# A change to a kernel

A Trainium2 kernel in raw Bass. Each change is traced through the code before it is run; then its result is given, and at the end why.

## The inputs

From the reference program:

~~~python
kernel_name = 'mk_gnn_ffn_d1_gnn_r8_e6b54f'
_drawn_inputs = setup_inputs
def setup_inputs(seed: int=0):
    np.random.seed(seed)
    _w = jnp.asarray
    def _rec_inputs():
        import jax
        import jax.numpy as jnp
        _gk = jax.random.key(seed)
        x = -0.0006008 + 1.001 * jax.random.normal(jax.random.fold_in(_gk, 1), (6250, 256), jnp.float32)
        src = jax.random.randint(jax.random.fold_in(_gk, 2), (100000,), 0, 6250, jnp.int32)
        dst = jax.random.randint(jax.random.fold_in(_gk, 3), (100000,), 0, 6250, jnp.int32)
        _o = jnp.argsort(dst, stable=True)
        src = src[_o]
        dst = dst[_o]
        return (x, src, dst)
    x, src, dst = _rec_inputs()
    def _L0_gnn_setup():
        import jax, jax.numpy as jnp
        import numpy as np
        N_NODES = 1250
        N_EDGES = 40000
        D_IN = 256
        D_OUT = 256
        key = jax.random.key(seed)
        k1, k2, k3, k4 = jax.random.split(key, 4)
        x = jax.random.normal(k1, (N_NODES, D_IN), dtype=jnp.float32)
        edge_index = jax.random.randint(k2, (2, N_EDGES), 0, N_NODES, dtype=jnp.int64)
        weight = jax.random.normal(k3, (2 * D_IN, D_OUT), dtype=jnp.float32) / np.sqrt(2 * D_IN)
        bias = jax.random.normal(k4, (D_OUT,), dtype=jnp.float32)
        return {'x': x, 'edge_index': edge_index, 'weight': weight, 'bias': bias}
    _L0_gnn_all = _L0_gnn_setup()
    _L0_gnn_in = {k: v for k, v in _L0_gnn_all.items() if k in ('weight', 'bias')}
    del _L0_gnn_all
    def _L0_ffn_setup():
        import math
        import jax, jax.numpy as jnp
        import numpy as np
        CAPACITY_FACTOR = 1.25
        key = jax.random.key(seed)
        ks = jax.random.split(key, 5)
        B, L, D, F, E = (8, 1024, 256, 1024, 8)
        h = jax.random.normal(ks[0], (B, L, D), dtype=jnp.float32)
        gate_w = jax.random.normal(ks[1], (D, E), dtype=jnp.float32) * 0.02
        gate_b = jnp.zeros((E,), dtype=jnp.float32)
        w1 = jax.random.normal(ks[2], (E, D, F), dtype=jnp.float32) * (1.0 / math.sqrt(D))
        b1 = jnp.zeros((E, F), dtype=jnp.float32)
        w2 = jax.random.normal(ks[3], (E, F, D), dtype=jnp.float32) * (1.0 / math.sqrt(F))
        b2 = jnp.zeros((E, D), dtype=jnp.float32)
        return {'h': h, 'gate_w': gate_w, 'gate_b': gate_b, 'w1': w1, 'b1': b1, 'w2': w2, 'b2': b2}
    _L0_ffn_all = _L0_ffn_setup()
    _L0_ffn_in = {k: v for k, v in _L0_ffn_all.items() if k in ('gate_w', 'gate_b', 'w1', 'b1', 'w2', 'b2')}
    del _L0_ffn_all
    return {'x': x, 'src': src, 'dst': dst, 'L0_gnn_weight': _L0_gnn_in['weight'], 'L0_gnn_bias': _L0_gnn_in['bias'], 'L0_ffn_gate_w': _L0_ffn_in['gate_w'], 'L0_ffn_gate_b': _L0_ffn_in['gate_b'], 'L0_ffn_w1': _L0_ffn_in['w1'], 'L0_ffn_b1': _L0_ffn_in['b1'], 'L0_ffn_w2': _L0_ffn_in['w2'], 'L0_ffn_b2': _L0_ffn_in['b2']}
def setup_inputs(seed=0):
    import zlib
    import numpy as np
    out = dict(_drawn_inputs(seed))
    spreads = {'L0_ffn_gate_b': (0.0, 0.1), 'L0_ffn_b1': (0.0, 0.8), 'L0_ffn_b2': (0.0, 0.8)}
    factors = {}
    for name, (base, spread) in spreads.items():
        noise = np.random.default_rng([zlib.crc32(name.encode()), seed]).standard_normal(out[name].shape)
        drawn = base * np.exp(spread * noise) if base else spread * noise
        out[name] = jnp.asarray(drawn.astype(out[name].dtype))
    for name, factor in factors.items():
        out[name] = (out[name] * factor).astype(out[name].dtype)
    return out
~~~

## The kernel

This version passes the check below. Parts that the changes do not touch are left out, as marked.

~~~python
import numpy as np
import concourse.bass as bass
from concourse import mybir
from contextlib import ExitStack
FP32 = mybir.dt.float32
BF16 = mybir.dt.bfloat16
I32 = mybir.dt.int32
I16 = mybir.dt.int16
ALU = mybir.AluOpType
ACT = mybir.ActivationFunctionType
AX = mybir.AxisListType.X
P = 128
N = 6250
D = 256
E_EDGES = 100000
NB = -(-N // P)
LAST = N - (NB - 1) * P
TQ = 4
QE = TQ * P
QH = 98
NQ = 2 * QH
QS = 4
# ... lines 23 to 25 left out
GN = 32
GB = P // GN
# ... lines 28 to 31 left out
NG = NB // XG
EX = 8
# ... lines 34 to 38 left out
SLOTS = CH * P
# ... lines 40 to 42 left out
AW = D + 1
TRIPS = NQ // QS
# ... lines 45 to 55 left out
def gnn_moe_layer(nc, x, src, dst, gnn_w, gnn_b, gate_w, gate_b, w1, b1, w2, b2, out):
    ds = bass.ds
# ... lines 58 to 61 left out
    with ctx:
# ... lines 63 to 66 left out
        def sem(name):
            return ctx.enter_context(nc.semaphore(name))
        w1_sb = sb("w1_sb", [P, KD, EX * F], FP32)
        w2_sb = sb("w2_sb", [P, JF, EX * D], FP32)
        acc = sb("acc", [P, NB * AW], FP32)
        ring = sb("ring", [P, 2 * TQ, AW], FP32)
        dst_t = sb("dst_t", [P, NQ + 1, TQ], I16)
        src_t = sb("src_t", [P, NQ + 2, TQ], I16)
        idx = sb("idx", [P, QS * TQ], I32)
# ... lines 76 to 80 left out
        block0 = sb("block0", [P, NB], FP32)
        node_id = sb("node_id", [P, NB], FP32)
# ... lines 83 to 86 left out
        off1 = sb("off1", [P, NB], FP32)
        rstd1 = sb("rstd1", [P, NB], FP32)
# ... lines 89 to 93 left out
        qtab = sb("qtab", [1, NQ + 1, 2], I16)
        mask = sb("mask", [P, 2, GB], FP32)
# ... lines 96 to 148 left out
        qsf = carve(w2_flat, at + 10 * QE + 40, 2)
        vmax = carve(w2_flat, at + 10 * QE + 42, 1)[0:1, :]
        tabs = [carve(w2_flat, at + 10 * QE + 48 + i * 2 * TABW, 2 * TABW)[0:1, :] for i in range(4)]
        one_row = carve(w2_flat, at + 10 * QE + 48 + 8 * TABW, P)[0:1, :]
        ps_q = [pb(f"ps_q{i}", [P, 512]) for i in range(2)]
        ps_a = pb("ps_a", [P, 4, P])
        ps_b = pb("ps_b", [P, 512])
        ps_y = pb("ps_y", [P, 512])
        ps_h = pb("ps_h", [P, 512])
        ps_t = pb("ps_t", [P, JF, P])
        stage_clear = sem("stage_clear")
        stage_in = sem("stage_in")
        const_in = sem("const_in")
        b1_in = sem("b1_in")
        consts = sem("consts")
        pool_step = sem("pool_step")
        pool_turn = sem("pool_turn")
        sp_turn = sem("sp_turn")
        xin_in = [sem(f"xin_in{g}") for g in range(NG)]
        xin_rest = sem("xin_rest")
        var1_ready = sem("var1_ready")
        ln1_ready = sem("ln1_ready")
        rstd_ready = sem("rstd_ready")
        xn_dve = sem("xn_dve")
        acc_clear = sem("acc_clear")
        filler = sem("filler")
        xn_act = sem("xn_act")
        fill_out = sem("fill_out")
        tail_in = sem("tail_in")
        xn_out = sem("xn_out")
        stage_f = sem("stage_f")
        edges_t = sem("edges_t")
        edges_copied = sem("edges_copied")
        qblocks = sem("qblocks")
        qrow = sem("qrow")
        qbase = sem("qbase")
        dst_folded = sem("dst_folded")
        extra_idx = sem("extra_idx")
        extra_in = sem("extra_in")
        extra_sel = sem("extra_sel")
        extra_visit = sem("extra_visit")
        extra_added = sem("extra_added")
        qtab_ready = sem("qtab_ready")
        weights_in = sem("weights_in")
        idx_ready = sem("idx_ready")
# ... lines 194 to 199 stand in the diff
        valid_ready = sem("valid_ready")
        xb_in = sem("xb_in")
        xb_free = sem("xb_free")
        cat_ready = sem("cat_ready")
        cat_ps = sem("cat_ps")
        catt_ready = sem("catt_ready")
        z_ready = sem("z_ready")
        norm_ready = sem("norm_ready")
        x1_ready = sem("x1_ready")
        var2_ready = sem("var2_ready")
        stat2_ready = sem("stat2_ready")
        deg_ready = sem("deg_ready")
        ln2_ready = sem("ln2_ready")
        xl_ready = sem("xl_ready")
        xl_ps = sem("xl_ps")
        xlt_ready = sem("xlt_ready")
        logit_ps = sem("logit_ps")
        logit_ready = sem("logit_ready")
        exp_ready = sem("exp_ready")
        hot_ready = sem("hot_ready")
        count_ps = sem("count_ps")
        row_ready = sem("row_ready")
        x1_out = sem("x1_out")
        disp_out = sem("disp_out")
        code_ready = sem("code_ready")
        ends_ready = sem("ends_ready")
        xs_in = sem("xs_in")
        ys_in = sem("ys_in")
        bias_ready = sem("bias_ready")
        xc_ready = sem("xc_ready")
        xc_ps = sem("xc_ps")
        xct_ready = sem("xct_ready")
        hid_ps = sem("hid_ps")
        hid_ready = sem("hid_ready")
        hidt_ps = sem("hidt_ps")
        hidt_ready = sem("hidt_ready")
        y_ready = sem("y_ready")
        y_read = sem("y_read")
        res_ready = sem("res_ready")
        res_out = sem("res_out")
        res_kept = sem("res_kept")
        replay_in = [sem(f"replay_in{s}") for s in range(NRB)]
        replay_out = [sem(f"replay_out{s}") for s in range(NRB)]
        block = ctx.enter_context(nc.Block())
        def late_slot(t):
            return t - LATE
        @block.sync
        def _(sp):
            def load_x(g):
# ... lines 249 to 254 left out
                if g == NG - 1:
                    for lo, hi in ((0, LASTA), (LASTA, LAST)):
                        sp.dma_start(xin[g][lo:hi, (XG - 1) * D:XG * D], x[(NB - 1) * P + lo:(NB - 1) * P + hi, :]
                                     ).then_inc(xin_in[g], 16)
            def store_xn(g):
# ... lines 260 to 262 left out
                if g == NG - 1:
                    for lo, hi in ((0, LASTA), (LASTA, LAST)):
                        sp.dma_start(xn_d[(NB - 1) * P + lo:(NB - 1) * P + hi, :],
# ... lines 266 to 289 left out
            sp.sem_inc(sp_turn, 1)
# ... lines 291 to 301 left out
            blk, blk2 = sp.alloc_register("node_block"), sp.alloc_register("next_node_block")
            code = [sp.alloc_register(n) for n in ("chunk_row", "chunk_expert")]
            last, end, t_reg = (sp.alloc_register(n) for n in ("last_node_slot", "chunk_end", "slot"))
            def next_block(t, known):
                if known is None:
                    sp.load([blk2], ntab[0:1, ds(t, 1)])
                    return sp.snap(sp.snap(blk2, min_val=0, max_val=NB - 2) * P)
# ... lines 309 to 314 left out
            def load_xs(u):
                sp.sem_inc(sp_turn, 1)
                sp.load(code, ctab[0:1, ds(u, 1), :])
                sp.dma_start(xs[:, :], disp_d[ds(sp.snap(code[0], min_val=0, max_val=EX * SLOTS), P), :]
                             ).then_inc(xs_in, 16)
            def keep_result(u):
                sp.wait_ge(res_ready, u + 1)
                sp.sem_inc(sp_turn, 1)
                sp.dma_start(res_d[ds(u * P, P), :], ys[:, :]).then_inc(res_kept, 16)
            def load_ys(u, kept=False):
                sp.load(code, ctab[0:1, ds(u, 1), :])
                first = sp.snap(code[0], min_val=0, max_val=EX * SLOTS)
                e = sp.snap(code[1], min_val=0, max_val=EX - 1)
# ... lines 328 to 331 left out
                sp.dma_start(ys[:, :], disp_d[ds(first, P), :]).then_inc(ys_in, 16)
# ... lines 333 to 336 left out
            def next_rows_in(t, u, prev=True):
                sp.wait_ge(code_ready, u + 2)
                if prev:
                    sp.sem_inc(sp_turn, 1)
# ... lines 341 to 343 left out
            def trip(t, node=True, chunk=True, known=None, rows=P, next_known=None, next_rows=P, next_node=True,
# ... lines 345 to 349 left out
                if node:
                    if known is None:
                        sp.load([blk], ntab[0:1, ds(t, 1)])
                    b = sp.snap(sp.snap(blk, min_val=0, max_val=NB - 2) * P) if known is None else known * P
# ... lines 354 to 357 left out
                if chunk:
                    sp.wait_ge(xc_ready, u + 1)
                    sp.sem_inc(sp_turn, 1)
# ... lines 361 to 364 left out
            sp.sem_inc(sp_turn, 1)
# ... lines 366 to 368 left out
            with sp.Fori(0, EX - 1) as t:
                trip(t, chunk=False, weights=True)
                sp.wait_ge(disp_out, 16 * (t + 1))
                sp.sem_inc(sp_turn, 1)
# ... lines 373 to 377 left out
            with sp.Fori(0, PAIRS) as u:
# ... lines 379 to 383 left out
                sp.sem_inc(sp_turn, 1)
                next_rows_in(u * 2 + (C0 + 1), u)
            sp.load([last], ends[0:1, 0:1])
            sp.reg_mov(t_reg, TRIPS)
            with sp.While(lambda: sp.snap(t_reg) + 1 < sp.snap(last)):
                trip(sp.snap(t_reg, min_val=TRIPS, max_val=TABW - 4))
                sp.reg_add(t_reg, t_reg, 1)
            trip(sp.snap(t_reg, min_val=TRIPS, max_val=TABW - 4), next_known=NB - 1, next_rows=LAST)
            sp.reg_add(t_reg, t_reg, 1)
            trip(sp.snap(t_reg, min_val=TRIPS, max_val=TABW - 3), known=NB - 1, rows=LAST, next_node=False)
            sp.reg_add(t_reg, t_reg, 1)
            trip(sp.snap(t_reg, min_val=TRIPS, max_val=TABW - 2), node=False)
# ... lines 396 to 399 left out
            sp.sem_inc(sp_turn, 1)
            sp.load([end], ends[0:1, 1:2])
            with sp.While(lambda: sp.snap(t_reg) < sp.snap(end)):
                trip(sp.snap(t_reg, min_val=TRIPS, max_val=NSLOTS - 3), node=False, prev=False)
# ... lines 404 to 406 left out
            sp.sem_inc(sp_turn, 1)
        @block.gpsimd
        def _(pool):
# ... lines 410 to 422 left out
            pool.memset(ring[:, :, D:AW], 1.0).then_inc(pool_step, 1)
# ... lines 424 to 439 left out
            pool.memset(mask[:, 0, :], 1.0)
            pool.memset(mask[:, 1, :], 0.0).then_inc(pool_step, 1)
            pool.wait_ge(pool_step, 2)
            for g in range(1, GB):
                pool.memset(mask[0:g * GN, 0, g:g + 1], 0.0)
                pool.memset(mask[0:g * GN, 1, g:g + 1], 1.0)
            pool.iota(lane[:, :], [[1, P]], base=0, channel_multiplier=0, allow_small_or_imprecise_dtypes=True)
            pool.iota(block0[:, :], [[P, NB]], base=0, channel_multiplier=0, allow_small_or_imprecise_dtypes=True)
            pool.iota(node_id[:, :], [[P, NB]], base=0, channel_multiplier=1, allow_small_or_imprecise_dtypes=True)
# ... lines 449 to 463 left out
            for h in range(2):
# ... lines 465 to 470 left out
                pool.tensor_tensor(full, full, low, ALU.add).then_inc(dst_folded, 1)
            pool.wait_ge(xn_out, 16 * (NG + 2))
            last, end, t_reg = (pool.alloc_register(n) for n in ("last_node_slot", "chunk_end", "slot"))
            def extra_windows():
                v, v_end = (pool.alloc_register(m) for m in ("window", "window_end"))
                pool.wait_ge(qtab_ready, 1)
                pool.sem_inc(pool_turn, 1)
                pool.load([v_end], ends[0:1, 2:3])
                pool.reg_mov(v, 1)
                with pool.While(lambda: pool.snap(v) < pool.snap(v_end)):
                    with pool.Fori(0, NQ) as q:
                        pool.wait_ge(extra_idx, q + 1)
                        pool.sem_inc(pool_turn, 1)
# ... lines 484 to 487 left out
                    pool.reg_mov(v, v_end)
            extra_windows()
            def gather(t, k, j):
                if j == 0 and k % 2 == 0:
                    pool.wait_ge(idx_ready, t * 2 + (k // 2 + 1))
                pool.wait_ge(ring_free, (t * QS + k) * TQ + j + 1)
                pool.sem_inc(pool_turn, 1)
# ... lines 495 to 498 left out
            def dispatch(t, rows=P, fill=False):
                pool.wait_ge(x1_out, 16)
                if fill:
                    pool.sem_inc(pool_turn, 1)
                    pool.wait_ge(fill_out, 16 * (t + 1))
                    pool.sem_inc(pool_turn, 1)
                pool.wait_ge(row_ready, t + 1)
                pool.sem_inc(pool_turn, 1)
# ... lines 507 to 509 left out
            def results(t):
                pool.wait_ge(res_ready, late_slot(t) + 1)
                pool.sem_inc(pool_turn, 1)
# ... lines 513 to 520 left out
            def replay(r):
                s, use = r % NRB, r // NRB
                pool.wait_ge(replay_in[s], 16 * (use + 1))
                pool.sem_inc(pool_turn, 1)
# ... lines 525 to 527 left out
            def replays(part):
                for r in range(REPLAYS[part - 1] if part else 0, REPLAYS[part]):
# ... lines 530 to 541 left out
            with pool.Fori(0, EX) as t:
                for k in range(1, QS):
# ... lines 544 to 546 left out
            with pool.Fori(EX, TRIPS - 1) as t:
                for k in range(1, QS):
# ... lines 549 to 551 left out
            for k in range(1, QS):
                quad(TRIPS - 1, k)
            scatters(TRIPS - 1, chunk=False)
            pool.wait_ge(ring_free, 2 * TQ + NQ * TQ)
# ... lines 556 to 560 left out
            pool.reg_mov(t_reg, TRIPS)
            with pool.While(lambda: pool.snap(t_reg) + 1 < pool.snap(last)):
                scatters(pool.snap(t_reg))
                pool.reg_add(t_reg, t_reg, 1)
            for part, rows in ((1, P), (2, P), (3, LAST)):
                scatters(pool.snap(t_reg), rows=rows)
                pool.reg_add(t_reg, t_reg, 1)
                replays(part)
            pool.wait_ge(ends_ready, 1)
            pool.sem_inc(pool_turn, 1)
            pool.load([end], ends[0:1, 1:2])
            with pool.While(lambda: pool.snap(t_reg) < pool.snap(end)):
# ... lines 573 to 579 left out
        def _(act):
            def rsqrt_start(to, of, tmp, plus=0.0):
                act.activation(tmp, of, ACT.Ln, bias=plus)
                act.drain()
                return act.activation(to, tmp, ACT.Exp, scale=-0.5)
            act.preload_act_table_set("natural_log_exp_and_others")
            act.wait_ge(consts, 1)
            def rstd_start(first, groups):
                lo, hi = first * XG, (first + groups) * XG
                act.wait_ge(var1_ready, first + groups)
# ... lines 590 to 592 left out
            for m, to in enumerate((src_t, dst_t)):
                for h, ps in enumerate((ps_a, ps_t)):
                    act.wait_ge(edges_t, 2 * m + h + 1)
                    act.activation(to[:, h * QH:(h + 1) * QH, :].rearrange("p q j -> p j q"),
# ... lines 597 to 608 left out
            def gather_rows(t, half):
                act.activation(idx[:, half * 2 * TQ:(half + 1) * 2 * TQ].rearrange("p (q j) -> p q j", j=TQ),
                               src_t[:, ds(t * QS + half * 2, 2), :], ACT.Copy).then_inc(idx_ready, 1)
            def extra_windows():
                v, v_end = (act.alloc_register(m) for m in ("window", "window_end"))
                act.wait_ge(qtab_ready, 1)
                act.load([v_end], ends[0:1, 2:3])
                act.reg_mov(v, 1)
                with act.While(lambda: act.snap(v) < act.snap(v_end)):
                    with act.Fori(0, NQ) as q:
# ... lines 619 to 621 left out
                    act.wait_ge(extra_added, NQ + 1)
                    act.reg_mov(v, v_end)
# ... lines 624 to 626 left out
            blk = act.alloc_register("node_block")
            code = [act.alloc_register(n) for n in ("chunk_row", "chunk_expert")]
            last, end, t_reg = (act.alloc_register(n) for n in ("last_node_slot", "chunk_end", "slot"))
            def prepare_node(t, known=None):
                if known is None:
                    act.load([blk], ntab[0:1, ds(t, 1)])
                    known = act.snap(blk, min_val=0, max_val=NB - 2)
# ... lines 634 to 637 left out
                act.activation(cat[:, D:2 * D], acc[:, ds(known * AW, D)], ACT.Identity, scale=sm[:, 21:22]
                               ).then_inc(cat_ready, 1)
            def late_trip(t, node=True, prev=True, next_node=True, next_known=None):
# ... lines 641 to 652 left out
                e = act.snap(code[1], min_val=0, max_val=EX - 1)
# ... lines 654 to 660 left out
                hidden(c, 1, ps_q[0])
# ... lines 662 to 711 left out
            def trip(t, up=None, next_known=None):
# ... lines 713 to 715 left out
                if up is not None:
# ... lines 717 to 719 left out
                    e = act.snap(code[1], min_val=0, max_val=EX - 1)
# ... lines 721 to 728 left out
                act.wait_ge(ring_free, (t * QS + 2) * TQ + 2 * TQ)
# ... lines 730 to 747 left out
            act.reg_mov(t_reg, TRIPS)
            with act.While(lambda: act.snap(t_reg) + 1 < act.snap(last)):
                late_trip(act.snap(t_reg, min_val=TRIPS, max_val=TABW - 4))
                act.reg_add(t_reg, t_reg, 1)
            late_trip(act.snap(t_reg, min_val=TRIPS, max_val=TABW - 3), next_known=NB - 1)
            act.reg_add(t_reg, t_reg, 1)
            late_trip(act.snap(t_reg, min_val=TRIPS, max_val=TABW - 2), next_node=False)
            act.reg_add(t_reg, t_reg, 1)
            late_trip(act.snap(t_reg, min_val=TRIPS, max_val=TABW - 1), node=False)
# ... lines 757 to 759 left out
            with act.While(lambda: act.snap(t_reg) < act.snap(end)):
                late_trip(act.snap(t_reg, min_val=TRIPS, max_val=NSLOTS - 1), node=False, prev=False)
# ... lines 762 to 764 left out
        def _(pe):
            pe.sem_inc(ring_free, 2 * TQ)
            pe.sem_inc(xl_ps, 1)
            pe.sem_inc(y_ready, 1)
            pe.sem_inc(visit_done, 1)
            pe.wait_ge(consts, 1)
            pe.wait_ge(stage_f, 1)
            for m, staged in enumerate((src_f, dst_f)):
                for h, ps in enumerate((ps_a, ps_t)):
                    if m:
                        pe.wait_ge(edges_copied, h + 1)
                        pe.wait_ge(dst_folded, h + 1)
                    for j in range(TQ):
                        last = pe.transpose(ps[:, j, 0:QH], staged[0:QH, h * QE + j * P:h * QE + (j + 1) * P],
                                            ident[0:QH, 0:QH])
                    last.then_inc(edges_t, 1)
            pe.wait_ge(b1_in, 16)
            pe.wait_ge(edges_copied, 3)
            pe.transpose(ps_a[:, 0, 0:EX * JF], b1_r, ident[0:EX * JF, 0:EX * JF]).then_inc(edges_t, 1)
            pe.wait_ge(qblocks, 1)
            for m in range(6):
                to = ps_b[0:1, m * QH:(m + 1) * QH] if m < 4 else ps_h[0:1, (m - 4) * QH:(m - 3) * QH]
                last = pe.matmul(to, qmf[0:QH, m:m + 1], ident[0:QH, 0:QH],
                                 start=True, stop=True)
            last.then_inc(qrow, 1)
            pe.wait_ge(vrow, 1)
            pe.matmul(ps_b[:, 0:TABW], one_row[:, 0:P], tabs[3][:, 0:TABW], start=True, stop=True
                      ).then_inc(valid_ps, 1)
            code = [pe.alloc_register(m) for m in ("chunk_row", "chunk_expert")]
            last, end, t_reg = (pe.alloc_register(m) for m in ("last_node_slot", "chunk_end", "slot"))
            pe.wait_ge(qtab_ready, 2)
            def extra_windows():
                v, v_end, i = (pe.alloc_register(m) for m in ("window", "window_end", "extra"))
                pe.load([v_end], ends[0:1, 2:3])
                pe.reg_mov(v, 1)
                pe.reg_mov(i, 1)
                with pe.While(lambda: pe.snap(v) < pe.snap(v_end)):
                    with pe.Fori(0, NQ) as q:
                        pe.reg_mov(v, 1)
                        with pe.While(lambda: pe.snap(v) < pe.snap(v_end)):
                            pe.wait_ge(extra_sel, pe.snap(i))
                            pe.wait_ge(extra_in, 16 * TQ * (q + 1))
                            for j in range(TQ):
                                mm = pe.matmul(ps_q[0][:, 0:AW], sel[:, 0, j, :], ring[:, j, 0:AW],
                                               start=(j == 0), stop=(j == TQ - 1))
                            mm.then_inc(extra_visit, 1)
                            pe.reg_add(i, i, 1)
                            pe.reg_add(v, v, 1)
            extra_windows()
# ... lines 814 to 819 stand in the diff
                                   start=(j == 0), stop=(j == TQ - 1), skip_group_check=True)
                    mm.then_inc(ring_free, 1)
                    if j == TQ - 1:
                        pe.matmul(ps[:, AW + 1:AW + 2], ones[:, :], ones[:, 0:1], start=True, stop=True,
                                  skip_group_check=True).then_inc(visit_done, 1)
                    if j < len(between):
                        between[j]()
            def trip(t, u=None, quads=True, node=True, prev=True, up_half=False, down_half=False, rows=P):
                chunk = not quads
                u = late_slot(t) if u is None else u
                c = u + 1
                def load_expert():
                    pe.load(code, ctab[0:1, ds(u, 1), :])
                def expert():
                    return pe.snap(code[1], min_val=0, max_val=EX - 1)
                def cat_transposes():
                    pe.wait_ge(cat_ready, t + 1)
                    for k in range(2 * KD):
                        last_ = pe.transpose(ps_a[:, k, :], cat[:, k * P:(k + 1) * P], ident[:, :])
                    last_.then_inc(cat_ps, 1)
                def xc_transposes():
                    pe.wait_ge(xc_ready, c)
                    for k in range(KD):
                        last_ = pe.transpose(ps_t[:, k, :], hid[:, k * P:(k + 1) * P], ident[:, :])
                    last_.then_inc(xc_ps, 1)
                def linear(h):
                    if h == 0:
                        pe.wait_ge(catt_ready, t + 1)
                    for k in (2 * h, 2 * h + 1):
                        last_ = pe.matmul(ps_a[:, 0:KD, :], cat_t[:, k, :], gw_sb[:, k, :],
                                          start=(k == 0), stop=(k == 2 * KD - 1))
                    if h == 1:
                        last_.then_inc(z_ready, 1)
                def up(h):
                    if h == 0:
                        pe.wait_ge(xct_ready, c)
                    elif quads:
                        pe.wait_ge(hid_ready, 2 * c - 1)
                    to = ps_q[0] if h and not quads else ps_h
                    for k in range(KD):
                        last_ = pe.matmul(to[:, :], xc_t[:, k, :],
                                          w1_sb[:, k, ds(expert() * F + h * 512, 512)],
                                          start=(k == 0), stop=(k == KD - 1))
                    last_.then_inc(hid_ps, 1)
                def hid_transposes(h):
# ... lines 865 to 916 left out
                if quads:
                    for k in range(QS):
# ... lines 919 to 931 left out
            pe.reg_mov(t_reg, TRIPS)
            with pe.While(lambda: pe.snap(t_reg) < pe.snap(last) + 1):
                trip(pe.snap(t_reg, min_val=TRIPS, max_val=TABW - 2), quads=False)
                pe.reg_add(t_reg, t_reg, 1)
            trip(pe.snap(t_reg, min_val=TRIPS, max_val=TABW - 1), quads=False, node=False, rows=LAST)
# ... lines 937 to 939 left out
            with pe.While(lambda: pe.snap(t_reg) < pe.snap(end)):
                trip(pe.snap(t_reg, min_val=TRIPS, max_val=NSLOTS - 1), quads=False, node=False, prev=False)
                pe.reg_add(t_reg, t_reg, 1)
        @block.vector
        def _(dve):
            dve.sem_inc(extra_added, 1)
            def edge_lists():
                dve.memset(src_t[:, NQ:NQ + 2, :], 0)
                dve.memset(dst_t[:, NQ:NQ + 1, :], PAD_DST)
                dve.memset(ps_q[1][:, 0:AW], 0.0)
# ... lines 950 to 965 left out
            def quad_windows():
                dve.tensor_copy(qb[0:QH, :], qgi[0:QH, :])
                dve.tensor_tensor(qsf[0:QH, :], qfirst[0:QH, :], qlo[0:QH, :], ALU.add)
# ... lines 969 to 978 left out
            def quad_table():
                dve.wait_ge(qrow, 1)
                dve.memset(qtab[0:1, NQ:NQ + 1, :], 0)
                dve.tensor_reduce(vmax, ps_h[0:1, 0:NQ], AX, ALU.max)
                dve.tensor_copy(qtab[0:1, 0:NQ, :].rearrange("o q m -> o m q"),
                                ps_b[0:1, 0:4 * QH].rearrange("o (m q) -> o m q", m=2))
                dve.drain()
                dve.tensor_scalar(ends[:, 2:3], vmax, 1.0, None, ALU.add).then_inc(qtab_ready, 1)
            def slot_tables():
                count, ta, tb, tc = tabs
                dve.memset(ta[:, :], float(NB))
                dve.drain()
                dve.tensor_reduce(ta[:, 0:TRIPS], ps_b[0:1, 0:NQ].rearrange("o (u k) -> o u k", k=QS), AX, ALU.min)
# ... lines 992 to 1015 left out
                dve.tensor_tensor(other[:, 1:TABW], cur[:, 0:TABW - 1], count[:, 0:TABW - 1], ALU.add)
                dve.drain()
                dve.tensor_copy(ntab[:, :], other[:, 0:TABW])
                dve.tensor_scalar(last_f[:, :], other[:, TRIPS + 1:TRIPS + 2], -1.0, float(TRIPS + NB), ALU.mult, ALU.add)
# ... lines 1020 to 1044 left out
            def rstds(first, groups):
                lo, hi = first * XG, (first + groups) * XG
                var, mean, r, tmp = mv1[:, 2 * lo + 1:2 * hi:2], mv1[:, 2 * lo:2 * hi:2], nt1[:, lo:hi], ln1[:, lo:hi]
                dve.wait_ge(ln1_ready, first // 2 + 1)
                dve.scalar_tensor_tensor(out=tmp, in0=var, scalar=EPS, in1=r, op0=ALU.add, op1=ALU.mult)
                dve.drain()
                dve.tensor_tensor(tmp, tmp, r, ALU.mult)
                dve.drain()
                dve.tensor_scalar(tmp, tmp, -0.5, 1.5, ALU.mult, ALU.add)
                dve.drain()
                dve.tensor_tensor(rstd1[:, lo:hi], tmp, r, ALU.mult)
                dve.drain()
                dve.scalar_tensor_tensor(out=off1[:, lo:hi], in0=mean, scalar=-1.0, in1=rstd1[:, lo:hi],
                                         op0=ALU.mult, op1=ALU.mult).then_inc(rstd_ready, 1)
            def normal(g):
                for b in range(XA, XG):
                    c = g * XG + b
                    xn = dve.tensor_scalar(xin[g][:, b * D:(b + 1) * D], xin[g][:, b * D:(b + 1) * D],
                                           mv1[:, 2 * c:2 * c + 1], rstd1[:, c:c + 1], ALU.subtract, ALU.mult)
                xn.then_inc(xn_dve, 1)
            dve.memset(dst_i[ROWSA:QH, QE:2 * QE], PAD_DST)
            dve.memset(src_i[ROWSA:QH, QE:2 * QE], 0).then_inc(stage_clear, 1)
            dve.memset(acc[:, :], 0.0)
            stats(0)
            edge_lists()
            stats(1)
            rstds(0, 2)
            for g in range(NG):
                normal(g)
                if g + 2 < NG:
                    stats(g + 2)
                if g == 1:
                    quad_windows()
                if g % 2 and g + 1 < NG:
                    rstds(g + 1, min(2, NG - g - 1))
                if g == 3:
                    quad_table()
            dve.drain()
            dve.wait_ge(consts, 1)
            dve.wait_ge(edges_copied, 5)
            def selection(q, s, window):
                return dve.scalar_tensor_tensor(
                    out=sel[:, s, :, :], in0=lane[:, :].rearrange("p (j m) -> p j m", j=1).to_broadcast((P, TQ, P)),
                    scalar=block0[:, ds(window, 1)],
                    in1=dst_t[:, ds(q, 1), :].rearrange("p q j -> p (q j)").rearrange("p (j m) -> p j m", m=1)
                    .to_broadcast((P, TQ, P)),
# ... lines 1091 to 1097 stand in the diff
            pending = [[dve.alloc_register(f"first_block{i}"), dve.alloc_register(f"first_group{i}")] for i in range(2)]
            blk = dve.alloc_register("node_block")
            last, end, t_reg = (dve.alloc_register(m) for m in ("last_node_slot", "chunk_end", "slot"))
            def extra_windows():
                v, v_end, i, b = (dve.alloc_register(m) for m in ("window", "window_end", "extra", "window_block"))
                first, group = pending[0]
                dve.load([v_end], ends[0:1, 2:3])
                dve.reg_mov(v, 1)
                dve.reg_mov(i, 1)
                with dve.While(lambda: dve.snap(v) < dve.snap(v_end)):
                    with dve.Fori(0, NQ) as q:
                        dve.load(pending[0], qtab[0:1, ds(q, 1), :])
                        dve.reg_mov(v, 1)
                        with dve.While(lambda: dve.snap(v) < dve.snap(v_end)):
                            visits = dve.snap(i)
                            selection(q, 0, dve.snap(v, min_val=0, max_val=NB - 1)).then_inc(extra_sel, 1)
                            dve.wait_ge(extra_visit, visits)
                            dve.tensor_copy(sent[:, 0:AW], ps_q[0][:, 0:AW])
                            dve.drain()
                            for part in range(2):
                                dve.reg_add(b, first, v)
                                dve.reg_add(b, b, part)
                                with dve.While(lambda: dve.snap(b) < NB):
                                    add_part(sent, part, dve.snap(b, min_val=0, max_val=NB - 1),
                                             dve.snap(group, min_val=0, max_val=GB - 1))
                                    dve.reg_add(b, b, NB)
                            dve.drain()
# ... lines 1125 to 1146 stand in the diff
                    dve.load([blk], ntab[0:1, ds(t, 1)])
                    return dve.snap(blk, min_val=0, max_val=NB - 2)
                return known
            def prepare_node(t, known=None):
                c = block_of(t, known)
                def s0():
                    dve.tensor_scalar(sm[:, 21:22], acc[:, ds(c * AW + D, 1)], 1.0, None, ALU.max)
                def s1():
                    dve.reciprocal(sm[:, 21:22], sm[:, 21:22]).then_inc(deg_ready, 1)
                return [s0, s1]
            def chains(*steps):
                steps = [list(c) for c in steps if c]
                for r in range(max([len(c) for c in steps], default=0)):
                    if r:
                        dve.drain()
                    for c in steps:
                        if r < len(c):
                            c[r]()
            def nothing():
                pass
            def finish_row(t):
                def s0():
                    dve.wait_ge(count_ps, t + 1)
                    dve.tensor_tensor(g8[:, 6, :], ps_b[:, D:D + EX], seen[:, :], ALU.add)
                    dve.tensor_scalar(sm[:, 24:25], sm[:, 19:20], float(-SLOTS), float((EX + RV) * SLOTS - 1),
                                      ALU.mult, ALU.add)
                def s1():
                    dve.tensor_tensor(g8[:, 6, :], g8[:, 6, :], hot[:, :], ALU.mult)
                    dve.tensor_tensor(seen[:, :], ps_b[:, D + EX:D + 2 * EX], seen[:, :], ALU.add)
                def s2():
                    dve.tensor_reduce(sm[:, 22:23], g8[:, 6, :], AX, ALU.max)
                    dve.wait_ge(exp_ready, t + 1)
                    dve.reciprocal(sent[:, C_GATE:C_GATE + 1], sm[:, 17:18])
                def s3():
                    dve.tensor_scalar(sm[:, 23:24], sm[:, 22:23], float(CAP), float(EX * SLOTS), ALU.is_gt, ALU.mult)
                    dve.tensor_tensor(sm[:, 24:25], sm[:, 22:23], sm[:, 24:25], ALU.add)
                def s4():
                    dve.tensor_tensor(slot[:, :], sm[:, 23:24], sm[:, 24:25], ALU.add).then_inc(row_ready, 1)
                return [s0, s1, s2, s3, s4]
            def new_row(t, known):
                def s0():
                    dve.wait_ge(norm_ready, t + 1)
                    dve.wait_ge(exp_ready, t + 1)
                    dve.wait_ge(x1_out, 16 * (t + 1))
                    dve.scalar_tensor_tensor(out=row[:, 0:D], in0=ps_a[:, 0:KD, :].rearrange("p k d -> p (k d)"),
                                             scalar=sm[:, 6:7], in1=xb[:, :],
                                             op0=ALU.mult, op1=ALU.add).then_inc(xb_free, 1)
                    dve.tensor_copy(row[:, C_NODE:C_NODE + 1], node_id[:, ds(known, 1)])
                def s1():
                    dve.tensor_tensor(row[:, 0:D], row[:, 0:D], gb_sb[:, :], ALU.add).then_inc(x1_ready, 1)
# ... lines 1197 to 1200 left out
                def s4():
                    dve.tensor_scalar(sm[:, 10:11], sm[:, 9:10], EPS, None, ALU.add)
                return [s0, s1, s2, s3, s4]
            def normalise_row(t):
# ... lines 1205 to 1209 left out
                def s1():
                    dve.tensor_scalar(sm[:, 13:14], sm[:, 13:14], -0.5, 1.5, ALU.mult, ALU.add)
# ... lines 1212 to 1233 left out
            def choose(u, whole=True):
# ... lines 1235 to 1241 left out
                def top_up():
                    dve.tensor_tensor(have, have, full, ALU.add)
# ... lines 1244 to 1251 left out
                def s4():
                    dve.tensor_tensor(take, hit, taken[:, :], ALU.mult)
                    dve.tensor_scalar(ctab[0:1, ds(u + 1, 1), 1], sm[0:1, 28:29], float(EX), None, ALU.add)
                def s5():
                    dve.tensor_reduce(sm[0:1, 29:30], take, AX, ALU.max)
                    dve.scalar_tensor_tensor(out=taken[:, :], in0=hit, scalar=float(P), in1=taken[:, :],
                                             op0=ALU.mult, op1=ALU.add)
                def s6():
                    dve.scalar_tensor_tensor(out=sm[0:1, 30:31], in0=sm[0:1, 27:28], scalar=float(-SLOTS),
                                             in1=sm[0:1, 29:30], op0=ALU.mult, op1=ALU.add)
                def s7():
                    dve.tensor_scalar(ctab[0:1, ds(u + 1, 1), 0], sm[0:1, 30:31], float(EX * SLOTS), None, ALU.add)
                def s8():
                    dve.sem_inc(code_ready, 1)
                return [s0] + ([top_up] if whole else []) + [s1, s2, s3, s4, s5, s6, s7, s8]
            def result(u, t=None):
                c = u + 1
                y, keep, lim = b2_b, cat[:, 0:D], cat[:, D:2 * D]
                def s0():
# ... lines 1271 to 1274 left out
                    dve.scalar_tensor_tensor(out=y[:, :], in0=ps_y[:, 0:D], scalar=ys[:, C_GATE:C_GATE + 1],
                                             in1=b2_b[:, :], op0=ALU.mult, op1=ALU.add).then_inc(y_read, 1)
                def s2():
                    dve.tensor_scalar(lim, y[:, :], -1e4, 1e4, ALU.max, ALU.min)
                    dve.tensor_tensor(keep, y[:, :], y[:, :], ALU.is_equal)
                def s3():
                    dve.tensor_tensor(lim, lim, keep, ALU.mult)
                def s4():
                    dve.tensor_scalar(keep.bitcast(I32), y[:, :], 0.0, 0.0, ALU.mult, ALU.is_equal)
                def s5():
                    dve.copy_predicated(lim, keep.bitcast(I32), y[:, :])
                    dve.tensor_copy(ys[:, C_NODE:C_NODE + 1].bitcast(I32), ys[:, C_NODE:C_NODE + 1])
                def s6():
                    dve.tensor_tensor(ys[:, 0:D], lim, ys[:, 0:D], ALU.add)
                def s7():
                    dve.sem_inc(res_ready, 1)
                return [s0, s2, s3, s4, s5, s6, s7]
            def trip(t, pick=None, take=None):
                known = dve.snap(blk, min_val=0, max_val=NB - 2)
                picks = [] if pick is None else choose(pick)
                turn(t, 0)
                chains(route(t), picks[:5])
                turn(t, 1)
                chains([] if take is None else result(take, t), picks[5:])
                turn(t, 2)
                chains(new_row(t, known), finish_row(t))
                turn(t, 3)
                dve.drain()
                chains(prepare_node(t + 1), normalise_row(t))
            def late_trip(t, known=None, node=True, prev=True, next_node=True, next_known=None):
                u = late_slot(t)
                if known is None:
                    known = dve.snap(blk, min_val=0, max_val=NB - 2)
                chains(route(t) if prev else [], choose(u, whole=prev))
                chains(result(u, t if node else None), finish_row(t) if prev else [])
                chains(new_row(t, known) if node else [])
                if node:
                    dve.drain()
                    chains(normalise_row(t))
                    if next_node:
                        chains(prepare_node(t + 1, next_known))
            extra_windows()
            dve.wait_ge(const_in, 16 * 4)
            chains(prepare_node(0))
            dve.reg_mov(pending[1][0], 0)
# ... lines 1320 to 1325 stand in the diff
                trip(t, pick=-1)
            with dve.Fori(0, PAIRS) as u:
                trip(u * 2 + C0, take=u)
# ... lines 1329 to 1334 stand in the diff
            dve.reg_mov(t_reg, TRIPS)
            with dve.While(lambda: dve.snap(t_reg) + 1 < dve.snap(last)):
                late_trip(dve.snap(t_reg, min_val=TRIPS, max_val=TABW - 4))
                dve.reg_add(t_reg, t_reg, 1)
            late_trip(dve.snap(t_reg, min_val=TRIPS, max_val=TABW - 4), next_known=NB - 1)
            dve.reg_add(t_reg, t_reg, 1)
            late_trip(dve.snap(t_reg, min_val=TRIPS, max_val=TABW - 3), known=NB - 1, next_node=False)
            dve.reg_add(t_reg, t_reg, 1)
            late_trip(dve.snap(t_reg, min_val=TRIPS, max_val=TABW - 2), node=False)
            dve.reg_add(t_reg, t_reg, 1)
            dve.drain()
            dve.tensor_scalar(g8[0:1, 4, :], seen[0:1, :], float(CAP), float(P - 1), ALU.min, ALU.add)
            dve.drain()
            dve.tensor_copy(left_i, g8[0:1, 4, :])
            dve.drain()
            dve.tensor_scalar(left_i, left_i, 7, None, ALU.logical_shift_right)
            dve.drain()
            dve.tensor_copy(g8[0:1, 5, :], left_i)
            dve.drain()
            dve.scalar_tensor_tensor(out=g8[0:1, 7, :], in0=taken[:, :], scalar=-1.0 / P, in1=g8[0:1, 5, :],
                                     op0=ALU.mult, op1=ALU.add)
            dve.drain()
            dve.tensor_reduce(sm[0:1, 27:28], g8[0:1, 7, :], AX, ALU.add)
            dve.drain()
            dve.scalar_tensor_tensor(out=sm[0:1, 28:29], in0=sm[0:1, 27:28], scalar=3.0, in1=last_f[:, :],
                                     op0=ALU.add, op1=ALU.add)
            dve.drain()
            dve.tensor_copy(ends[0:1, 1:2], sm[0:1, 28:29])
            dve.drain().then_inc(ends_ready, 1)
            dve.load([end], ends[0:1, 1:2])
            with dve.While(lambda: dve.snap(t_reg) < dve.snap(end)):
                late_trip(dve.snap(t_reg, min_val=TRIPS, max_val=NSLOTS - 4), node=False, prev=False)
                dve.reg_add(t_reg, t_reg, 1)
            chains(result(late_slot(dve.snap(t_reg))))
_INS = ["x", "src", "dst", "L0_gnn_weight", "L0_gnn_bias", "L0_ffn_gate_w", "L0_ffn_gate_b",
        "L0_ffn_w1", "L0_ffn_b1", "L0_ffn_w2", "L0_ffn_b2"]
def kernel(**inputs):
    import concourse.bacc as _bacc
    from concourse.bass_utils import run_bass_kernel_spmd as _run
    nc = _bacc.Bacc("TRN2", target_bir_lowering=False, num_devices=1, dynamic_dma_scratch_size=2048)
    arrays, args = {}, []
    for name in _INS:
        a = np.ascontiguousarray(inputs[name])
        arrays[f"in_{name}"] = a
        args.append(nc.dram_tensor(f"in_{name}", a.shape, mybir.dt.from_np(a.dtype), kind="ExternalInput").ap())
# ... lines 1380 to 1383 left out
~~~

## The check

Each version is built for the chip and then run in the instruction-level simulator with its race detector on. The run must end, and the outputs must be finite and agree with the reference within bounds. A version can fail by a data race, a semaphore race, a deadlock, NaN or inf, wrong values, a read of memory that it has not written, or a refusal by the build. The simulator fills memory that was never written with NaN and refuses most reads of bytes that still belong to an earlier tile. The race detector takes semaphore waits and drains, with what follows from them, as order. Queue order serves between TensorE's matmuls and transposes, except in the row-tile case below; on another engine it does not order a compute instruction's write after an earlier compute instruction's read, whatever the distance. It also counts as data races, when nothing orders them, two engines on one PSUM bank and 32-partition quadrant, reads included; two matmuls from different row tiles of one tiling mode into one bank and quadrant; and two Pool instructions in which different Q7 cores both read or both write the same 16 partitions, the cores being counted from each operand's start partition. A wait on an engine's compute instruction covers its earlier compute instructions. Most reads of SBUF or PSUM bytes last written under another tensor's name are refused, padding included.

## Change 1, to the kernel above

~~~diff
--- before.py
+++ after.py
@@ -194,6 +194,7 @@
         gathered = [sem(f"gathered{s}") for s in range(2 * TQ)]
         ring_free = sem("ring_free")
         sel_ready = sem("sel_ready")
+        sum_read = sem("sum_read")
         visit_done = sem("visit_done")
         vrow = sem("vrow")
         valid_ps = sem("valid_ps")
@@ -814,6 +815,7 @@
             def quad(t, k, between):
                 ps = ps_q[k % 2]
                 pe.wait_ge(sel_ready, t * QS + k + 1)
+                pe.wait_ge(sum_read, t * QS + k + 1)
                 for j in range(TQ):
                     pe.wait_ge(gathered[(k % 2) * TQ + j], 16 * (2 * t + k // 2 + 1))
                     mm = pe.matmul(ps[:, 0:AW], sel[:, k % 2, j, :], ring[:, (k % 2) * TQ + j, 0:AW],
@@ -1091,7 +1093,7 @@
                     op0=ALU.add, op1=ALU.is_equal)
             def add_part(sums, part, b, first):
                 to = acc[:, ds(b * AW, AW)]
-                dve.scalar_tensor_tensor(out=to, in0=sums[:, 0:AW], scalar=mask[:, part, ds(first, 1)], in1=to,
+                return dve.scalar_tensor_tensor(out=to, in0=sums[:, 0:AW], scalar=mask[:, part, ds(first, 1)], in1=to,
                                          op0=ALU.mult, op1=ALU.add)
             slot_tables()
             dve.drain()
@@ -1125,22 +1127,27 @@
                             dve.reg_add(i, i, 1)
                             dve.reg_add(v, v, 1)
                         dve.drain().then_inc(extra_added, 1)
+            wrapped = dve.alloc_register("wrapped")
+            def add_wrapped(s):
+                first, group = pending[s]
+                dve.reg_mov(wrapped, group)
+                with dve.While(lambda: dve.snap(wrapped) > 0):
+                    add_part(ps_q[s], 1, dve.snap(dve.snap(first) + 1, min_val=0, max_val=NB - 1),
+                             dve.snap(wrapped, min_val=0, max_val=GB - 1))
+                    dve.reg_mov(wrapped, 0)
             def add(s):
                 first, group = pending[s]
-                b = dve.snap(first, min_val=0, max_val=NB - 1)
-                add_part(ps_q[s], 0, b, dve.snap(group, min_val=0, max_val=GB - 1))
-                with dve.While(lambda: dve.snap(group) > 0):
-                    add_part(ps_q[s], 1, dve.snap(dve.snap(first) + 1, min_val=0, max_val=NB - 1),
-                             dve.snap(group, min_val=0, max_val=GB - 1))
-                    dve.reg_mov(group, 0)
+                return add_part(ps_q[s], 0, dve.snap(first, min_val=0, max_val=NB - 1),
+                                dve.snap(group, min_val=0, max_val=GB - 1))
             def turn(t, k):
                 s = (k + 1) % 2
                 dve.drain()
                 if k == 0:
                     dve.wait_ge(cat_ready, t + 1)
                 dve.wait_ge(visit_done, t * QS + k + 1)
-                add(s)
                 selection(dve.snap(t * QS + k + 1, min_val=0, max_val=NQ), s, 0).then_inc(sel_ready, 1)
+                add_wrapped(s)
+                add(s).then_inc(sum_read, 1)
                 dve.load(pending[s], qtab[0:1, ds(t * QS + k + 1, 1), :])
             def block_of(t, known):
                 if known is None:
@@ -1320,6 +1327,7 @@
             dve.reg_mov(pending[1][1], 0)
             dve.load(pending[0], qtab[0:1, 0:1, :])
             selection(0, 0, 0).then_inc(sel_ready, 1)
+            dve.sem_inc(sum_read, 1)
             with dve.Fori(0, EX) as t:
                 trip(t)
             with dve.Fori(EX, C0) as t:
@@ -1329,6 +1337,8 @@
                 trip(u * 2 + (C0 + 1), pick=u)
             dve.drain()
             dve.wait_ge(visit_done, NQ + 1)
+            dve.drain()
+            add_wrapped((NQ - 1) % 2)
             add((NQ - 1) % 2)
             dve.drain()
             dve.load([last], ends[0:1, 0:1])
~~~

### Trace

**Step 1. Hunks in order.**
- Hunk 1 allocates one semaphore, `sum_read`.
- Hunk 2 adds a PE wait in `quad`, `pe.wait_ge(sum_read, t * QS + k + 1)`, ahead of the matmuls into `ps_q[k % 2]`.
- Hunk 3 makes `add_part` return its instruction.
- Hunk 4 adds a DVE register `wrapped`, splits `add` into `add_wrapped` (part 1, loop) and `add` (part 0), stops zeroing `group`, and moves `selection` in `turn` ahead of both. `add` now increments `sum_read`.
- Hunk 5 adds `dve.sem_inc(sum_read, 1)` after the first selection.
- Hunk 6 adds a drain and `add_wrapped((NQ - 1) % 2)` before the last `add`.

**Step 2. Numbering.** Let q = t*QS + k, with QS = 4, NQ = 196 and TRIPS = 49. Quad q writes `ps_q[q % 2]` and reads `sel[:, q % 2]`. PE opens with `pe.sem_inc(visit_done, 1)`, so `visit_done >= q + 1` means quads 0 to q-1 are finished. Turn q has s = (q+1) % 2. It folds quad q-1 from `ps_q[s]`, builds the selection for q+1 in `sel[:, s]`, and loads `pending[s]` with row q+1.

**Step 3. Can PE overwrite a bank that DVE is still reading?** Before the change `sel_ready` was raised after the adds, so it also covered their reads. Now `selection(...).then_inc(sel_ready, 1)` precedes them. Quad q+1, which writes `ps_q[s]`, now also waits for `sum_read >= q+2`. The values are 1 from `sem_inc`, then one per turn, so turn q brings it to q+2.
- q = 0: the add reads `ps_q[1]` and raises 2; quad 1 waits for 2.
- q = 100: the add reads `ps_q[1]` (quad 99) and raises 102; quad 101 waits for 102.
- q = 194: the add reads `ps_q[1]` (quad 193) and raises 196; quad 195 waits for 196.

The optional `add_wrapped` read comes earlier on DVE, and a wait on an engine's compute instruction covers its earlier compute instructions. The line `add(s).then_inc(sum_read, 1)` closes the read against the new matmul. Meanwhile quad q works in the other tensor of `ps_q`, so the bank collision that the Trainium skill describes in "PSUM — Partial Sum Buffer" does not arise there.

**Step 4. Does the early selection overwrite `sel` under a matmul?** `sel[:, s]` was last read by quad q-1. `dve.wait_ge(visit_done, t * QS + k + 1)` stands before the selection, and its increment is on the ones matmul after that quad's TQ matmuls. TensorE matmuls complete in program order. The wait closes both this and the PSUM read after write.

**Step 5. Quad 0 and the bare `sem_inc`.** The Trainium skill warns in "PSUM — Partial Sum Buffer" that a sequencer increment is no completion signal. Does `dve.sem_inc(sum_read, 1)` let quad 0 into `ps_q[0]` while the extra-window copy still reads it? Quad 0 also waits for `sel_ready >= 1`, raised by `selection(0, 0, 0)`, an engine instruction after every extra-window copy. So quad 0 takes no data order from the `sem_inc`.

Could the wait for 1 be met by different increments? The `sem_inc` is earlier in DVE's own stream than any add, so the first unit always comes from it. Every later unit comes from an add, one per turn, each turn opening with a drain. No clear exists. This closes too.

**Step 6. Deadlock.** Turn q needs `visit_done >= q+1`, hence quad q-1, hence `sum_read >= q` from turn q-2. Between selection and add there is no wait, only the register loop. Quad q+1 needs turn q. Each dependency points to a lower index, and the start is supplied by the pre-increments. The `cat_ready` wait at k = 0 keeps its place ahead of both increments. No cycle.

**Step 7. Registers.** The old loop zeroed `group` to leave itself; part 0 now runs afterwards and needs `group` intact. `dve.reg_mov(wrapped, group)` followed by `dve.reg_mov(wrapped, 0)` ends the loop after at most one pass and leaves `group` alone. With group = 3: part 1 uses `mask[:, 1, 3]` on block first+1, then part 0 uses `mask[:, 0, 3]` on block first. With group = 0 only part 0 runs.

Does a nonzero leftover `group` matter? `dve.load(pending[s], ...)` rewrites it in the same turn, after the add, and the last use is the final fold. `wrapped` is written at every call before it is read.

The language reference warns that values built from a register go stale. `While` conditions and operands are built with `dve.snap` after the move, so that rule is kept. `first` is snapped both inside the loop and again after it, each by its own `dve.snap(first...)`. Which snapshot the builder caches across a loop is not shown.

**Step 8. Order among writes to `acc`.** Part 1 writes columns of block first+1 and part 0 writes block first: 257 columns each, disjoint. Neither needs the other's result. The next turn can touch the same block, but `turn` opens with `dve.drain()`. After turn 3, the printed `dve.drain()` precedes `prepare_node(t + 1)`, so the degree read of `acc` follows the last add. ACT's read of `acc` has its own wait in left-out lines 634-637; the adds still precede `deg_ready`.

**Step 9. First turn and last fold.** Turn 0 has s = 1. `pending[1]` is (0, 0), `ps_q[1][:, 0:AW]` was memset to 0.0 in `edge_lists`, so the add contributes zero. At the end (NQ-1) % 2 = 1. `pending[1]` holds row 195, loaded in turn 194. `visit_done >= 197` covers quad 195, and the extra drain orders earlier `acc` writes. Both parts are called, so no wrapped sum is lost. This closes with the right values.

**Step 10. Who else leaned on `sel_ready`?** The only printed wait on it is in `quad`. The sharp place is the late `up(1)`, which writes `ps_q[0]`, while turn 195 reads quad 194 from `ps_q[0]`. Turn 195's add still precedes `prepare_node(49)` and everything later on DVE. Only an unseen wait on `sel_ready` 197 would lose cover; PE lines 865-916 and 919-931 are left out, so this cannot be settled from print.

**Step 11. Legality.** The add's operands are the old ones: one PSUM input, SBUF `acc`, a `[P, 1]` mask scalar. The Trainium skill allows one PSUM tensor input to a VectorE instruction. One more semaphore and one register are added; nothing printed approaches the 256 semaphores on the core, of which some are reserved. `ps_q` gains no new writer, and no new bytes are read.

**Step 12. Weighing.** No fault appears in the printed lines. The riskiest access is quad q+1's matmul into `ps_q[s]` after the add has moved behind the selection; `pe.wait_ge(sum_read, t * QS + k + 1)` closes it with the increment on `add`. The remaining doubt is an unseen wait on `sel_ready`, or the builder's handling of snapshots after a loop. The forecast is that the version should pass.

Verdict before the run: it passes the check (chance of passing: 85 in 100).

### Result

The version passed the check. It also gave the right result on a Trainium2 chip.

## Why change 1 passed

A near version failed with a data race:

~~~text
PsumBankConflict: PSUM bank conflict (core 0): PE WRITE(ps_q1) and the earlier DVE READ(ps_q1) both use PSUM bank 1, partitions 0-31, and nothing orders them: the earlier instruction is DVE instruction #199 and engine PE is only synchronized with DVE instructions through #198.
[cut]
~~~

From that version to this one:

~~~diff
--- before.py
+++ after.py
@@ -1094,5 +1094,5 @@
             def add_part(sums, part, b, first):
                 to = acc[:, ds(b * AW, AW)]
-                dve.scalar_tensor_tensor(out=to, in0=sums[:, 0:AW], scalar=mask[:, part, ds(first, 1)], in1=to,
+                return dve.scalar_tensor_tensor(out=to, in0=sums[:, 0:AW], scalar=mask[:, part, ds(first, 1)], in1=to,
                                          op0=ALU.mult, op1=ALU.add)
             slot_tables()
@@ -1128,12 +1128,16 @@
                             dve.reg_add(v, v, 1)
                         dve.drain().then_inc(extra_added, 1)
+            wrapped = dve.alloc_register("wrapped")
+            def add_wrapped(s):
+                first, group = pending[s]
+                dve.reg_mov(wrapped, group)
+                with dve.While(lambda: dve.snap(wrapped) > 0):
+                    add_part(ps_q[s], 1, dve.snap(dve.snap(first) + 1, min_val=0, max_val=NB - 1),
+                             dve.snap(wrapped, min_val=0, max_val=GB - 1))
+                    dve.reg_mov(wrapped, 0)
             def add(s):
                 first, group = pending[s]
-                b = dve.snap(first, min_val=0, max_val=NB - 1)
-                add_part(ps_q[s], 0, b, dve.snap(group, min_val=0, max_val=GB - 1))
-                with dve.While(lambda: dve.snap(group) > 0):
-                    add_part(ps_q[s], 1, dve.snap(dve.snap(first) + 1, min_val=0, max_val=NB - 1),
-                             dve.snap(group, min_val=0, max_val=GB - 1))
-                    dve.reg_mov(group, 0)
+                return add_part(ps_q[s], 0, dve.snap(first, min_val=0, max_val=NB - 1),
+                                dve.snap(group, min_val=0, max_val=GB - 1))
             def turn(t, k):
                 s = (k + 1) % 2
@@ -1143,6 +1147,6 @@
                 dve.wait_ge(visit_done, t * QS + k + 1)
                 selection(dve.snap(t * QS + k + 1, min_val=0, max_val=NQ), s, 0).then_inc(sel_ready, 1)
-                add(s)
-                dve.sem_inc(sum_read, 1)
+                add_wrapped(s)
+                add(s).then_inc(sum_read, 1)
                 dve.load(pending[s], qtab[0:1, ds(t * QS + k + 1, 1), :])
             def block_of(t, known):
@@ -1334,4 +1338,6 @@
             dve.drain()
             dve.wait_ge(visit_done, NQ + 1)
+            dve.drain()
+            add_wrapped((NQ - 1) % 2)
             add((NQ - 1) % 2)
             dve.drain()
~~~

The place most likely to break is the fold's read of `ps_q[s]`. With `selection(...).then_inc(sel_ready, 1)` ahead of the fold, `sel_ready` no longer says that the bank has been read. PE may write quad q+1 there only on `pe.wait_ge(sum_read, t * QS + k + 1)`.

`add(s).then_inc(sum_read, 1)` keeps this right. The increment sits on the part 0 instruction, which always runs and is now the last read of the bank; `add_wrapped(s)` goes before it, and a wait on an engine's compute instruction covers its earlier compute instructions.

The near version had `add(s)` and then a bare `dve.sem_inc(sum_read, 1)`. The PSUM page says that a sequencer instruction waits only for earlier ones to be dispatched, so its increment is not a completion signal. Its message fits: PE was synchronized through DVE #198, while the `ps_q1` read was #199. Likely #198 is the selection, which raised `sel_ready`, and #199 the part 0 add; the message prints neither line.

Attaching the increment needs `return` in `add_part` and an unconditional last instruction. Hence the optional part 1 moved forward and got its own register, leaving `group` nonzero for part 0.

The trace in hindsight. The forecast was right. Step 3 decided it: it followed `sum_read` to q+2 after turn q and named the increment on `add`. The values 2, 102 and 196 recount correctly, as do 197 in step 9 and 197 in step 10. Step 5 gave the rule about bare increments, but applied it only to the opening `sem_inc`, where `sel_ready` gives the order. Step 7 left the snapshots after the loop open, and step 10 rested on left-out PE lines; the pass shows no fault from either in the simulated run, and the chip gave the right result.

To carry over. When a semaphore is raised earlier than some reads it used to cover, check that the new semaphore for those reads is incremented by the last reading instruction, by a later compute instruction of that engine or by a drain, one that always runs, and not by a bare `sem_inc` with no drain or covering wait before it.
